# A change to a kernel

A Trainium2 kernel in raw Bass. Each change is traced through the code before it is run; then its result is given, and at the end why.

## The inputs

From the reference program:

~~~python
kernel_name = 'mk_decoder_postln_d4_seqx_r8_9a095b'
~~~

The reference program's inputs, by name, type and shape:

~~~text
x: float32 [16, 128, 128]
ctx_1024: float32 [16, 128, 128]
mask_BxSxS2_ik1: int32 [16, 128, 128]
mask_BxS2_if1: int32 [16, 128]
L0_attn_W_ih: float32 [80, 128]
L0_attn_W_hh: float32 [80, 20]
L0_attn_b_ih: float32 [80]
L0_attn_b_hh: float32 [80]
L0_attn_W_mu: float32 [3, 20]
L0_attn_b_mu: float32 [3]
L0_attn_W_sig: float32 [1, 20]
L0_attn_b_sig: float32 [1]
L0_xattn_Wq: float32 [128, 128]
L0_xattn_bq: float32 [128]
L0_xattn_Wk: float32 [128, 128]
L0_xattn_bk: float32 [128]
L0_xattn_Wv: float32 [128, 128]
L0_xattn_bv: float32 [128]
L0_xattn_Wo: float32 [128, 128]
L0_xattn_bo: float32 [128]
L0_ffn_g_info: float32 [12, 2, 128]
L0_ffn_W_qkv: float32 [128, 384]
L0_ffn_W_proj: float32 [128, 128]
L0_ffn_b_proj: float32 [128]
L1_attn_Wqkv: float32 [384, 128]
L1_attn_bqkv: float32 [384]
L1_attn_Wout: float32 [128, 128]
L1_attn_bout: float32 [128]
L1_attn_gamma: float32 [128]
L1_attn_beta: float32 [128]
L1_xattn_Wq: float32 [128, 128]
L1_xattn_bq: float32 [128]
L1_xattn_Wk: float32 [128, 128]
L1_xattn_bk: float32 [128]
L1_xattn_Wv: float32 [128, 128]
L1_xattn_bv: float32 [128]
L1_ffn_ln1_g: float32 [128]
L1_ffn_ln1_b: float32 [128]
L1_ffn_w1: float32 [512, 128]
L1_ffn_b1: float32 [512]
L1_ffn_ln2_g: float32 [512]
L1_ffn_ln2_b: float32 [512]
L1_ffn_w2: float32 [128, 512]
L1_ffn_b2: float32 [128]
L2_attn_q_w1: float32 [128, 512]
L2_attn_q_b1: float32 [512]
L2_attn_q_w2: float32 [512, 128]
L2_attn_q_b2: float32 [128]
L2_attn_k_w1: float32 [128, 512]
L2_attn_k_b1: float32 [512]
L2_attn_k_w2: float32 [512, 128]
L2_attn_k_b2: float32 [128]
L2_attn_v_w1: float32 [128, 512]
L2_attn_v_b1: float32 [512]
L2_attn_v_w2: float32 [512, 128]
L2_attn_v_b2: float32 [128]
L2_attn_proj_w: float32 [128, 128]
L2_attn_proj_b: float32 [128]
L2_xattn_Wq: float32 [128, 128]
L2_xattn_bq: float32 [128]
L2_xattn_Wk: float32 [128, 128]
L2_xattn_bk: float32 [128]
L2_xattn_Wv: float32 [128, 128]
L2_xattn_bv: float32 [128]
L2_xattn_Wo: float32 [128, 128]
L2_xattn_bo: float32 [128]
L2_ffn_ln1_g: float32 [128]
L2_ffn_ln1_b: float32 [128]
L2_ffn_w1: float32 [512, 128]
L2_ffn_b1: float32 [512]
L2_ffn_ln2_g: float32 [512]
L2_ffn_ln2_b: float32 [512]
L2_ffn_w2: float32 [128, 512]
L2_ffn_b2: float32 [128]
L3_attn_Wq: float32 [128, 128]
L3_attn_bq: float32 [128]
L3_attn_Wk: float32 [128, 8]
L3_attn_bk: float32 [8]
L3_attn_Wv: float32 [128, 8]
L3_attn_bv: float32 [8]
L3_attn_Wo: float32 [128, 128]
L3_attn_bo: float32 [128]
L3_xattn_ln_m_g: float32 [128]
L3_xattn_ln_m_b: float32 [128]
L3_xattn_ln_l_g: float32 [128]
L3_xattn_ln_l_b: float32 [128]
L3_xattn_Wq: float32 [128, 1024]
L3_xattn_Wkv: float32 [128, 2048]
L3_xattn_Wout: float32 [1024, 128]
L3_ffn_Wg: float32 [8, 128]
L3_ffn_W1: float32 [8, 512, 128]
L3_ffn_b1: float32 [8, 512]
L3_ffn_Wo: float32 [128, 256]
L3_ffn_bo: float32 [128]
~~~

## The kernel

This version passes the check below. Parts that the changes do not touch are left out, as marked.

~~~python
import math
from contextlib import ExitStack
import numpy as np
import concourse.bass as bass
from concourse import mybir
F32 = mybir.dt.float32
BF16 = mybir.dt.bfloat16
I32 = mybir.dt.int32
ACT = mybir.ActivationFunctionType
ALU = mybir.AluOpType
AXX = mybir.AxisListType.X
BATCH, TOK, DIM, HEADS = 16, 128, 128, 16
# ... lines 13 to 17 left out
FF = 512
# ... lines 19 to 23 left out
SCALE = 1.0 / math.sqrt(HD)
# ... lines 25 to 43 left out
W_REST = Columns(("x2", 512), ("mqa", 512), ("mqa_turned", 256), ("ff2_up", FF), ("ff2_down", FF))
# ... lines 45 to 50 left out
ROWS = Columns(("g_query", 128), ("lin_g", 128), ("lin_b", 128), ("ff1_bo", 128), ("ff2_g1", 128), ("ff2_b1", 128), ("ff2_g2", FF),
               ("ff2_b2", FF), ("ff2_up", FF), ("ff2_down", 128), ("moe_bo", 128), ("mu_b", 4))
COLS = Columns(("mlp_up", 12), ("mlp_down", 2), ("lat_mg", 1), ("lat_mb", 1), ("lat_lg", 1), ("lat_lb", 1),
               ("ff1_g1", 1), ("ff1_b1", 1), ("ff1_g2", 4), ("ff1_b2", 4))
CONST = Columns(("ident", 128), ("rel", 128), ("tri", 128), ("triT", 128), ("causal", 128),
                ("cos", 128), ("sin", 128), ("headmask", HEADS), ("tilemask", 4), ("foldmask", 4), ("blockmask", 128),
                ("regsel", 128), ("notreg", 1), ("regscale", 1), ("minushalf", 16),
                ("step", 128), ("earlier", 64), ("seqmask", BATCH), ("second", 1))
VAUG = slice(0, 512)
ARENA = 11200
ATT = Columns(("kept", 512), ("x", 128), ("c", 128), ("xcT", 128), ("qT", 128), ("kT", 128),
              ("wide", 512), ("P", 2048), ("PT", 2048), ("O", 128), ("OnT", 128), ("r", 128),
              ("m", 16), ("rec", 16), ("stats", 8), ("mv", 4), ("rstd", 1), ("m2", 4),
              ("regq", REG_ROWS))
QKV_KEPT = ATT.size
KEPT_END = QKV_KEPT + PAIRS * 384
assert KEPT_END + 1792 <= ARENA
MLP_SEQS = 4
MLP_GROUPS = BATCH // MLP_SEQS
MLP_TOK = MLP_SEQS * TOK
MLP = Columns(("kept", 512), ("xT", 2 * MLP_TOK), ("G", 6 * FF))
assert MLP.size <= QKV_KEPT
LAT = Columns(("n", 256), ("nT", 256), ("qT", 1024), ("kT", 2048),
              ("V", 2 * XH * XD), ("P", 2048), ("PT", 2048), ("O", 1024), ("r", 128),
              ("m", 16), ("rec", 16), ("stats", 16), ("mv", 4), ("rstd", 4))
MOE = Columns(("sig", 768), ("t", 1024), ("acc", 512), ("accT", 512), ("base", 256), ("r", 256), ("stats", 12), ("mv", 4),
              ("rstd", 2))
MOE_AT = LAT.at["kT"][0]
assert MOE_AT + MOE.size <= LAT.at["PT"][0]
FF1 = Columns(("xn", 128), ("xnT", 128), ("u", FF), ("uT", FF), ("xb", 128), ("r", 128), ("stats", 18), ("mv", 6),
# ... lines 81 to 87 stand in the diff
LIN_AT = QKV_KEPT + 1344
assert LIN_AT + LIN.size <= ARENA
for c in (ATT, MLP, LAT):
    assert c.size <= ARENA
def decoder(nc, x_tok, x_T, ctx_tok, ctx_T, mask, mask_row, w_early, w_late, w_last, w_rest, bias, cols, rows,
            const, out, last=S_MOE):
    ctx = ExitStack()
    with ctx:
        def sb(name, shape, dt=F32):
            return ctx.enter_context(nc.sbuf_tensor(name, shape, dt))
        def sem(name):
            return ctx.enter_context(nc.semaphore(name))
        x_all = sb("x_all", [128, BATCH, DIM])
        xT_all = sb("xT_all", [128, BATCH, TOK])
        ctx_all = xT_all
        ctxT_all = sb("ctxT_all", [128, BATCH, TOK])
        maskadd = sb("maskadd", [128, BATCH, TOK], BF16)
        WA = sb("WA", [128, max(W_EARLY.size, W_LATE.size)])
        WB = sb("WB", [128, W_REST.size])
        bias3 = sb("bias3", [128, 128 * BIAS_COLS], BF16)
        minus_round = sb("minus_round", [128, 1])
        plus_round = sb("plus_round", [128, 1])
        half_b = sb("half_b", [128, 128], BF16)
        R = sb("R", [128, ROWS.size])
        C = sb("C", [128, CONST.size])
        arena = [sb(f"arena{s}", [128, ARENA]) for s in range(2)]
        ident_b = sb("ident_b", [128, 128], BF16)
        causal_b = sb("causal_b", [128, 128], BF16)
        ones_b = sb("ones_b", [128, 128], BF16)
# ... lines 117 to 119 left out
        small = sb("small", [128, 112])
# ... lines 121 to 131 left out
        ps = [[ctx.enter_context(nc.psum_tensor(f"ps{s}_{k}", [128, 512], F32)) for k in range(4)]
              for s in range(2)]
        ident = C[:, CONST("ident")]
# ... lines 135 to 218 left out
        lin_s = sem("lin_s")
        lin_sm = sem("lin_sm")
        lin_relu = sem("lin_relu")
        lin_tri = sem("lin_tri")
        lin_oT = sem("lin_oT")
        lin_oT_sb = sem("lin_oT_sb")
        lin_o = sem("lin_o")
        lin_div = sem("lin_div")
        lin_on = sem("lin_on")
        lin_on_sb = sem("lin_on_sb")
        lin_yread = sem("lin_yread")
        h_sb = sem("h_sb")
        mid_var = sem("mid_var")
        mid_rstd = sem("mid_rstd")
        f_ready = sem("f_ready")
        f_fold = sem("f_fold")
        f_sums = sem("f_sums")
        f_var = sem("f_var")
        f_rstd = sem("f_rstd")
        f_xb = sem("f_xb")
        f_xn = sem("f_xn")
        f_xnT = sem("f_xnT")
        f_xnT_sb = sem("f_xnT_sb")
        f_up = sem("f_up")
        f_act = sem("f_act")
        f_uT = sem("f_uT")
        f_uT_sb = sem("f_uT_sb")
        f_y = sem("f_y")
# ... lines 247 to 253 stand in the diff
        mlp_ps = sem("mlp_ps")
        mlp_act = sem("mlp_act")
        mlp_out = sem("mlp_out")
        kept_sb = sem("kept_sb")
        w_qk = sem("w_qk")
        w_qk_sb = sem("w_qk_sb")
        w_s = sem("w_s")
        w_m = sem("w_m")
        w_e = sem("w_e")
        w_T = sem("w_T")
        w_Tsb = sem("w_Tsb")
        l_q = sem("l_q")
        l_qsb = sem("l_qsb")
        l_k = sem("l_k")
        l_ksb = sem("l_ksb")
        l_v = sem("l_v")
        l_vsb = sem("l_vsb")
        l_s = sem("l_s")
        l_sub = sem("l_sub")
        l_exp = sem("l_exp")
        l_rec = sem("l_rec")
        l_T = sem("l_T")
        l_Tsb = sem("l_Tsb")
        l_o = sem("l_o")
        l_osb = sem("l_osb")
        l_osum = sem("l_osum")
        ytail_read = sem("ytail_read")
        gate_ps = sem("gate_ps")
# ... lines 282 to 306 left out
        def rstd(pool, wait_sem, done_sem, run, i, s, cols, n=1, d=0):
            pool.wait_ge(wait_sem, nth(run, i, s + d))
            nc.gpsimd.tensor_tensor(v_(s, cols, "rstd", 0, n), v_(s, cols, "mv", 1, 2 * n - 1)[:, ::2] if n > 1
                                    else v_(s, cols, "mv", 1, 1),
                                    cst("minushalf")[:, 0:n], ALU.pow).then_inc(done_sem, 1)
        def stats(dve, s, cols, src, width=128, at=0):
            nc.vector.bn_stats(v_(s, cols, "stats", 0, 6), src)
            dve.drain()
            nc.vector.bn_aggr(v_(s, cols, "mv", at, 2), v_(s, cols, "stats", 0, 6))
# ... lines 316 to 318 left out
        def norm(dve, s, cols, dst, src, at=0):
            return nc.vector.tensor_scalar(dst, src, v_(s, cols, "mv", 2 * at, 1),
                                           v_(s, cols, "rstd", at, 1), ALU.subtract, ALU.mult)
        def norm_affine(dve, s, cols, dst, src, gamma, beta, at=0):
            nc.vector.scalar_tensor_tensor(dst, src, v_(s, cols, "mv", 2 * at, 1), R[:, ROWS(gamma)],
                                           ALU.subtract, ALU.mult)
            dve.drain()
            return nc.vector.scalar_tensor_tensor(dst, dst, v_(s, cols, "rstd", at, 1), R[:, ROWS(beta)],
# ... lines 327 to 342 left out
        def tail_stats(dve, run, i, s, cols, y, x=None):
# ... lines 344 to 346 left out
            stats(dve, s, cols, v_(s, cols, "r")).then_inc(var_ok, 1)
# ... lines 348 to 350 left out
        def transpose_x(pe, sub, i, s, cols, src="x", bank=0):
            pe.wait_ge(staged, nth(staged_run[sub], i, s))
            nc.tensor.transpose(ps[s][bank][:, 0:128], v_(s, cols, src), ident).then_inc(xT_ps, 1)
# ... lines 354 to 378 left out
        def has(n):
            return 0 <= n < BATCH
# ... lines 381 to 404 left out
        def satt_pool(pool, sub, kind):
# ... lines 406 to 421 left out
            def finish(n):
                pool.wait_ge(var_ok, of_run(tail_run[sub], n))
                nc.gpsimd.tensor_tensor(v_(n % 2, ATT, "rstd"), v_(n % 2, ATT, "mv", 1, 1), cst("minushalf")[:, 0:1],
                                        ALU.pow).then_inc(rstd_ok, 1)
            def side(n):
                nc.gpsimd.tensor_scalar(side_of(n), side_T[:, 1, :], cst("seqmask")[:, n:n + 1], None,
                                        ALU.mult).then_inc(side_ok, 1)
            if sub == S_REG:
                pool.wait_ge(sim_mid, 5)
                side(0)
                side(1)
            for k in att_steps():
                if sub == S_MQA and has(k + 1):
                    wides(k + 1)
                if has(k - 2):
                    finish(k - 2)
                    if sub == S_X0 and k - 2 >= BATCH - 2:
                        sim_product(pool, k - BATCH)
                if sub != S_MQA and has(k + 2):
                    wides(k + 2)
                if sub == S_REG and has(k + 4):
                    side(k + 4)
                if sub == S_REG and k in (0, 1):
                    reg_queries(pool, k + 2)
        def satt_pe(pe, sub, kind, W, name, bias_name, mask_kind, out_w=384, out_name=None):
            out_name = out_name or name
            a, st = att_run[sub], st_run[sub]
            def rows(t):
                return slice(32 * t, 32 * t + 32)
            def keys_of(n):
                return kept_of(sub, n, 1) if kind == "kept" else v_(n % 2, ATT, "kT")
            def entered(n):
                if sub == S_X0:
                    pe.wait_ge(var_ok, of_run(tail_run[S_LSTM], BATCH - 2 + n))
# ... lines 456 to 462 stand in the diff
                pe.wait_ge(seq_done, ready(sub, n))
                if n < 2:
                    entered(n)
                nc.tensor.transpose(x_part(sub, n), x_all[:, n, :], ident).then_inc(xT_ps, 1)
            def front_qk(n):
                if kind == "kept":
                    return
                pe.wait_ge(xT_sb, of_run(xt_run[sub], n))
                xT = v_(n % 2, ATT, "xcT")
                parts = [(name, 0, xT), (name, 128, ctxT_all[:, n, :] if kind == "cross" else xT)]
                if sub == S_MQA:
                    parts += [("mqa_turned", 0, xT), ("mqa_turned", 128, xT)]
                for m, (w, of, src) in enumerate(parts):
                    o = ps[n % 2][1][:, 128 * m:128 * m + 128]
                    nc.tensor.matmul(o, W[:, name_cols(w, of, 128)], src, start=True, stop=False,
                                     skip_group_check=True)
                    mm = nc.tensor.matmul(o, bias3[:, BIAS(w, of, 128)], ones_b[:, :], start=False, stop=True,
                                          skip_group_check=True)
                mm.then_inc(qkv_ps, 1)
            def front_v(n):
                if kind == "kept":
                    return
                o = v_part(sub, n)
                nc.tensor.matmul(o, ctxT_all[:, n, :] if kind == "cross" else v_(n % 2, ATT, "xcT"),
                                 W[:, name_cols(name, 256, 128)], start=True, stop=False, skip_group_check=True)
                add_bias(o, bias_name, 256, 128).then_inc(qkv_ps, 1)
            def scores(n):
                z = n % 2
# ... lines 491 to 505 left out
                elif n == 1:
                    if sub == S_MQA:
                        pe.wait_ge(f_var, LIN_STEPS + F1_STEPS + f2_count(BATCH + F2_R - 1))
# ... lines 509 to 576 left out
            def heads_T(n):
                s = n % 2
                pe.wait_ge(oT_sb, of_run(a, n))
                for t in range(GROUPS):
                    mm = nc.tensor.transpose(ps[s][3][:, t * 128:(t + 1) * 128],
                                             v_(s, ATT, "P", OT + 128 * t, 128), ident)
                mm.then_inc(o_ps, 1)
            def turned(n):
                pe.wait_ge(o_sb, of_run(a, n))
                to = ps[(n + 1) % 2][0][:, 256:384]
                if sub != S_REG:
                    nc.tensor.transpose(to, v_(n % 2, ATT, "O"), ident).then_inc(on_ps, 1)
                    return
                pe.wait_ge(reg_om, n + 1)
                nc.tensor.matmul(to, v_(n % 2, ATT, "O"), ident, start=True, stop=False, skip_group_check=True)
# ... lines 592 to 616 left out
            def reg_turn(n):
                pe.wait_ge(reg_e, n + 1)
                nc.tensor.transpose(ps[n % 2][1][:, 128:128 + REG_ROWS], reg_(n, "x")[0:REG_ROWS, :],
                                    ident[0:REG_ROWS, 0:REG_ROWS]).then_inc(reg_T, 1)
# ... lines 621 to 672 left out
        def satt_act(act, sub, kind):
            a, st = att_run[sub], st_run[sub]
            for k in att_steps():
# ... lines 676 to 682 left out
                if has(k):
                    for m, t in enumerate(T_ORDER):
                        act.wait_ge(sT_ps, of_run(st, k, GROUPS, m + 1))
                        nc.scalar.activation(v_(s, ATT, "PT", 512 * t, 512), ps[s][t][:, :], ACT.Exp,
                                             scale=SCALE).then_inc(pT_sb, 1)
# ... lines 688 to 716 left out
                if sub == S_REG and has(n):
                    act.wait_ge(reg_m, n + 1)
                    nc.scalar.activation(reg_(n, "x")[0:REG_ROWS, :], ps[n % 2][1][0:REG_ROWS, 0:128], ACT.Exp,
                                         bias=reg_(n, "m2", 1)[0:REG_ROWS, :], scale=SCALE,
# ... lines 721 to 728 left out
        def satt_dve(dve, sub, kind):
# ... lines 730 to 752 left out
            def divided(n):
# ... lines 754 to 757 left out
                nc.vector.reciprocal(rec, o[:, :, HD:HD + 1].rearrange("p h d -> p (h d)"))
# ... lines 759 to 765 left out
            def added(n):
# ... lines 767 to 772 left out
                stats(dve, n % 2, ATT, r).then_inc(var_ok, 1)
# ... lines 774 to 776 left out
            def reg_masked(n):
                m2 = v_(n % 2, ATT, "m2")
                nc.vector.reciprocal(m2[0:REG_ROWS, 3:4], m2[0:REG_ROWS, 1:2])
# ... lines 780 to 827 left out
        def loads(sp):
# ... lines 829 to 837 left out
            sp.dma_start(R[:, :], rows).then_inc(loaded, 16)
# ... lines 839 to 855 left out
        TERN = (("ff1_up", 0), ("ff1_down", 1), ("ff2_up", 2), ("ff2_down", 3))
# ... lines 857 to 859 left out
        def abs_act(act, n):
# ... lines 861 to 863 left out
            nc.scalar.activation(abs_out[:, 256 * half:256 * half + 256], W_of(name, 256 * half, 256), ACT.Abs,
                                 accum_out=small[:, SUMS[half] + k:SUMS[half] + k + 1])
            act.drain()
            act.sem_inc(w_sum, 1)
        def mean_pe(pe):
            pe.wait_ge(w_sum, 2 * len(TERN))
            for half, at in enumerate(SUMS):
                mm = nc.tensor.matmul(ps[1][1][:, 0:4], ones_f[:, :], small[:, at:at + 4], start=half == 0, stop=half == 1)
# ... lines 872 to 901 left out
        def const_dve(dve):
            dve.wait_ge(const_in, 32)
            nc.vector.tensor_copy(ident_b[:, :], ident)
# ... lines 905 to 907 left out
        def mean_dve(dve, n):
            mean, inv, back = small[:, 4:8], small[:, 8:12], small[:, 12:16]
            if n == 0:
                g = R[:, ROWS("g_query")]
# ... lines 912 to 914 left out
            if n == 1:
                nc.vector.tensor_reduce(small[:, 16:32], gsq[:, :].rearrange("p (h d) -> p h d", d=HD), AXX, ALU.add)
# ... lines 917 to 919 left out
            elif n == 3:
                nc.vector.reciprocal(inv, mean)
            else:
                nc.vector.reciprocal(back, inv).then_inc(w_mean, 1)
# ... lines 924 to 936 left out
        def start_pool(pool):
# ... lines 938 to 958 left out
            nc.gpsimd.tensor_tensor(small[:, 32:48], small[:, 16:32], cst("minushalf"), ALU.pow)
            pool.drain()
            gap()
            g3 = R[:, ROWS("g_query")].rearrange("p (h d) -> p h d", d=HD)
            nc.gpsimd.tensor_tensor(g3, g3, small[:, 32:48].unsqueeze(2).broadcast_to([128, HEADS, HD]), ALU.mult)
            for name, k in TERN:
# ... lines 965 to 971 left out
                quarters(lambda t, r, w: nc.gpsimd.tensor_scalar(t, w, small[:, 8 + k:9 + k], ROUND, ALU.mult, ALU.add))
                quarters(lambda t, r, w: nc.gpsimd.tensor_scalar(t, t, ROUND + 1.0, ROUND - 1.0, ALU.min, ALU.max))
                if k < 2:
                    quarters(lambda t, r, w: nc.gpsimd.tensor_scalar(r, t, -ROUND, small[:, 12 + k:13 + k], ALU.add,
# ... lines 976 to 1006 left out
        def fold_dve(dve, n):
# ... lines 1008 to 1021 left out
            if n == 10:
                dve.wait_ge(f_sums, 4)
                bo = R[:, ROWS("ff1_bo")]
# ... lines 1025 to 1035 left out
        def lstm_pe(pe):
# ... lines 1037 to 1084 left out
            nc.tensor.transpose(ps[0][1][:, 0:16], scan_t[:, 4, :], ident[0:16, 0:16])
            nc.tensor.transpose(ps[0][1][:, 16:32], scan_t[:, 5, :], ident[0:16, 0:16]).then_inc(scan_ps, 1)
        def lstm_act(act):
            for g in range(TOK):
# ... lines 1089 to 1096 left out
                nc.scalar.activation(tanh_c[:, :], cell, ACT.Tanh, scale=0.5).then_inc(cell_tanh, 1)
# ... lines 1098 to 1100 left out
            nc.scalar.activation(scan_t[:, 3, :], scan_t[:, 3, :], ACT.Exp, scale=-1.0).then_inc(scan_exp, 1)
        def lstm_dve(dve):
# ... lines 1103 to 1123 left out
            nc.vector.tensor_tensor(z, ms_bank[0:BATCH, :].rearrange("p (t n) -> p t n", n=4),
                                    R[0:BATCH, ROWS("mu_b")].unsqueeze(1).broadcast_to([BATCH, TOK, 4]), ALU.add)
# ... lines 1126 to 1147 left out
        def pos_pool(pool):
# ... lines 1149 to 1158 left out
            def body(i, ahead):
                for s in range(2):
                    rstd(pool, mid_var, mid_rstd, mid_run[S_LSTM], i, s, ATT)
                for s in range(2):
                    rstd(pool, var_ok, rstd_ok, tail_run[S_LSTM], i, s, ATT)
# ... lines 1164 to 1166 left out
        def pos_act(act):
            def front(i, d):
                for s in range(2):
# ... lines 1170 to 1175 left out
                    nc.scalar.activation(v_(s, ATT, "P", 0, 128), v_(s, ATT, "P", 0, 128), ACT.Exp,
                                         scale=mu_cols[:, 1, bass.ds(b, 1)]).then_inc(pos_w, 1)
# ... lines 1178 to 1188 left out
        def pos_pe(pe):
            with pe.Fori(0, PAIRS) as i:
                for s in range(2):
                    pe.wait_ge(pos_masked, nth(0, i, s))
                    nc.tensor.transpose(ps[s][0][:, 0:128], v_(s, ATT, "P", 128, 128), ident).then_inc(pos_T, 1)
# ... lines 1194 to 1198 left out
        def pos_dve(dve):
# ... lines 1200 to 1204 left out
            def body(i, ahead):
                for s in range(2):
                    dve.wait_ge(pos_sq, nth(0, i, s))
                    nc.vector.tensor_scalar(v_(s, ATT, "mv", 1, 1), v_(s, ATT, "m2", 0, 1), 1e-24, None,
                                            ALU.max).then_inc(mid_var, 1)
                for s in range(2):
                    dve.wait_ge(mid_rstd, nth(mid_run[S_LSTM], i, s))
                    dve.wait_ge(y_ps, nth(tail_run[S_LSTM], i, s))
                    nc.vector.scalar_tensor_tensor(v_(s, ATT, "r"), ps[s][1][:, 0:128], v_(s, ATT, "rstd"),
                                                   x_of(i, s), ALU.mult, ALU.add)
                    dve.drain()
                    stats(dve, s, ATT, v_(s, ATT, "r")).then_inc(var_ok, 1)
# ... lines 1217 to 1230 left out
        def sim_turn(pe, g, bank):
            pe.wait_ge(seq_done, ready(S_REG, 4 * g + 3))
            for q in range(4):
                mm = nc.tensor.transpose(bank[:, 128 * q:128 * q + 128], x_all[:, 4 * g + q, :], ident)
# ... lines 1235 to 1255 left out
        def sim_pe(pe):
# ... lines 1257 to 1266 left out
            nc.tensor.transpose(sim_bank[0:16, 0:128], small[:, 48:64], ident).then_inc(sim_rows, 1)
            pe.wait_ge(sim_mid, 2)
            nc.tensor.transpose(sim_bank[0:2, 128:144], small[0:16, 64:66], ident[0:16, 0:16]).then_inc(sim_rows, 1)
            pe.wait_ge(sim_mid, 3)
            nc.tensor.matmul(sim_bank[:, 144:146], ones_f[0:2, :], small[0:2, 68:70], start=True, stop=True,
                             skip_group_check=True).then_inc(sim_rows, 1)
            pe.wait_ge(sim_mid, 4)
            for side in range(2):
                mm = nc.tensor.transpose(sim_bank[:, 256 + 128 * side:384 + 128 * side],
                                         sides[:, side, :, :].rearrange("p t c -> p (t c)"), ident)
# ... lines 1277 to 1309 left out
        def sim_product(pool, g):
# ... lines 1311 to 1313 left out
            nc.gpsimd.tensor_tensor(heads(sim_(g, "dot")), heads(sim_(g, "q")),
                                    R[:, ROWS("g_query")].unsqueeze(1).broadcast_to([128, 4, 128]),
# ... lines 1316 to 1333 left out
        def sim_dve(dve):
# ... lines 1335 to 1339 left out
            def cosines(h):
# ... lines 1341 to 1343 left out
                nc.vector.reciprocal(y, y)
# ... lines 1345 to 1361 left out
            sim = small[:, 48:64]
# ... lines 1363 to 1366 left out
            nc.vector.tensor_reduce(small[0:16, 64:65], sim_bank[0:16, REG:TOK], AXX, ALU.max)
            nc.vector.tensor_reduce(small[0:16, 65:66], sim_bank[0:16, REG:TOK], AXX, ALU.min)
            dve.drain()
            nc.vector.tensor_scalar(small[0:16, 65:66], small[0:16, 65:66], -1.0, None, ALU.mult).then_inc(sim_mid, 1)
            dve.wait_ge(sim_rows, 2)
            nc.vector.tensor_reduce(small[0:2, 67:68], sim_bank[0:2, 128:144], AXX, ALU.max)
            dve.drain()
            nc.vector.tensor_scalar(small[0:2, 68:70], ident[0:2, 0:2], small[0:2, 67:68], None, ALU.mult).then_inc(sim_mid, 1)
            dve.wait_ge(sim_rows, 3)
            nc.vector.tensor_copy(small[:, 70:72], sim_bank[:, 144:146])
            dve.drain()
            nc.vector.tensor_tensor(small[:, 72:73], small[:, 70:71], small[:, 71:72], ALU.add)
            dve.drain()
            nc.vector.reciprocal(small[:, 73:74], small[:, 72:73])
            dve.drain()
            nc.vector.tensor_scalar(sim, sim, small[:, 71:72], small[:, 73:74], ALU.add, ALU.mult)
            dve.drain()
            pos = small[:, 80:96]
# ... lines 1385 to 1393 left out
            nc.vector.tensor_scalar(small[:, 96:112], pos4[:, 0, :], 1.0, None, ALU.add)
            dve.drain()
            nc.vector.tensor_copy(pos4[:, 0, :], small[:, 96:112])
# ... lines 1397 to 1406 left out
        def wide_pool(pool):
# ... lines 1408 to 1417 left out
            def body(i, ahead):
                if ahead:
                    stage(i, 2)
                for s in range(2):
                    rstd(pool, var_ok, rstd_ok, tail_run[S_X1], i, s, ATT)
            pairs(pool, stage, body)
        def wide_pe(pe):
            ones3 = ones_b[:, :]
            def front_x(i, d):
                for s in range(2):
                    pe.wait_ge(staged, nth(staged_run[S_X1], i, s + d))
                    nc.tensor.transpose(ps[s][2][:, 0:128], v_(s, ATT, "x"), ident).then_inc(xT_ps, 1)
# ... lines 1430 to 1441 left out
            def body(i, ahead):
# ... lines 1443 to 1449 left out
                for s in range(2):
                    pe.wait_ge(w_e, nth(0, i, s))
                    nc.tensor.transpose(ps[s][3][:, 0:128], v_(s, ATT, "P", 0, 128), ident).then_inc(w_T, 1)
# ... lines 1453 to 1464 left out
        def wide_act(act):
# ... lines 1466 to 1473 left out
            def body(i, ahead):
                for s in range(2):
                    act.wait_ge(w_m, nth(0, i, s))
                    nc.scalar.activation(v_(s, ATT, "P", 0, 128), ps[s][2][:, 0:128], ACT.Exp, scale=WSCALE,
# ... lines 1478 to 1488 left out
        def wide_dve(dve):
            with dve.Fori(0, PAIRS) as i:
# ... lines 1491 to 1496 left out
                for s in range(2):
                    dve.wait_ge(w_e, nth(0, i, s))
                    nc.vector.reciprocal(v_(s, ATT, "m2", 3, 1), v_(s, ATT, "m2", 1, 1))
# ... lines 1500 to 1504 left out
                    stats(dve, s, ATT, v_(s, ATT, "r")).then_inc(var_ok, 1)
# ... lines 1506 to 1508 left out
        F1_STEPS = F1_X + BATCH + F1_R
# ... lines 1510 to 1516 left out
        def ff1_pool(pool):
            def with_bias(n):
                pool.wait_ge(seq_done, ready(S_FF1, n))
                nc.gpsimd.tensor_tensor(f1_(n, "xb"), x_all[:, n, :], R[:, ROWS("ff1_bo")], ALU.add).then_inc(f_xb, 1)
            pool.wait_ge(f_fold, 8)
            for k in f1_steps():
# ... lines 1523 to 1525 left out
                pool.wait_ge(f_var, LIN_STEPS + f1_count(k))
                nc.gpsimd.tensor_tensor(f1_(k, "rstd", 0, taken), f1_(k, "mv", 1, 2 * taken - 1)[:, ::2],
# ... lines 1528 to 1530 left out
        def ff1_pe(pe):
            def turned_u(n):
                pe.wait_ge(f_act, n + 1)
                for t in range(4):
                    mm = nc.tensor.transpose(ps[n % 2][1][:, 128 * t:128 * t + 128], f1_(n, "u", 128 * t, 128), ident)
                mm.then_inc(f_uT, 1)
            def up(n):
# ... lines 1538 to 1541 left out
                add_bias(o, "ff1_up").then_inc(f_up, 1)
            def turned_x(n):
                pe.wait_ge(f_xn, n + 1)
                nc.tensor.transpose(ps[n % 2][2][:, 0:128], f1_(n, "xn"), ident).then_inc(f_xnT, 1)
            def down(n):
                pe.wait_ge(f_uT_sb, n + 1)
                if n + 2 >= BATCH:
                    pe.wait_ge(f_var, LIN_STEPS + f1_count(n - 1))
# ... lines 1550 to 1564 left out
        def ff1_act(act):
            for k in f1_steps():
# ... lines 1567 to 1570 left out
                if 0 <= n < BATCH:
                    act.wait_ge(f_up, n + 1)
                    nc.scalar.activation(f1_(n, "u"), ps[n % 2][0][:, :], ACT.Gelu).then_inc(f_act, 1)
                n = k + F1_XN
                if 0 <= n < BATCH:
                    act.wait_ge(f_xnT, n + 1)
                    nc.scalar.activation(f1_(n, "xnT"), ps[n % 2][2][:, 0:128], ACT.Identity,
                                         bias=bcols[:, COLS("ff1_b1")], scale=bcols[:, COLS("ff1_g1")]).then_inc(f_xnT_sb, 1)
        def ff1_dve(dve):
            for k in f1_steps():
                now, was = k, k - 1
                taken = 1 if k < 0 else 2 if k == 0 else 3
                if 0 <= k < BATCH:
                    dve.wait_ge(f_act, k + 1)
                    nc.vector.bn_stats(f1_(now, "stats", 6, 6), f1_(k, "u"))
                n = k + F1_X
                if 0 <= n < BATCH:
                    dve.wait_ge(seq_done, ready(S_FF1, n))
                    nc.vector.bn_stats(f1_(now, "stats", 0, 6), x_all[:, n, :])
                if k > -F1_X:
                    dve.wait_ge(f_rstd, LIN_STEPS + f1_count(was))
                n = k + F1_XN
                if 0 <= n < BATCH:
                    nc.vector.tensor_scalar(f1_(n, "xn"), x_all[:, n, :], f1_(was, "mv", 0, 1), f1_(was, "rstd", 0, 1),
                                            ALU.subtract, ALU.mult).then_inc(f_xn, 1)
                n = k - F1_R
                if 0 <= n < BATCH:
                    dve.wait_ge(f_y, BATCH + n + 1)
                    dve.wait_ge(f_xb, BATCH + n + 1)
                    nc.vector.scalar_tensor_tensor(f1_(n, "r"), ps[n % 2][3][:, 0:128], f1_(was, "rstd", 1, 1),
                                                   f1_(n, "xb"), ALU.mult, ALU.add)
                n = k - F1_OUT
                if 0 <= n < BATCH:
                    nc.vector.tensor_scalar(x_all[:, n, :], f1_(n, "r"), f1_(was, "mv", 4, 1), f1_(was, "rstd", 2, 1),
                                            ALU.subtract, ALU.mult).then_inc(seq_done, 1)
                n = k - F1_R
                if 0 <= n < BATCH:
                    dve.drain()
                    nc.vector.bn_stats(f1_(now, "stats", 12, 6), f1_(n, "r"))
                if k > BATCH:
                    continue
                dve.drain()
                for m in range(taken):
                    nc.vector.bn_aggr(f1_(now, "mv", 2 * m, 2), f1_(now, "stats", 6 * m, 6))
                dve.drain()
                v = f1_(now, "mv", 1, 2 * taken - 1)[:, ::2]
                nc.vector.tensor_scalar(v, v, LN_EPS, None, ALU.add).then_inc(f_var, 1)
        F2_X, F2_H, F2_IN, F2_N, F2_R, F2_OUT = 3, 2, 1, 1, 2, 3
        f2_beta = ps[1][3]
        def f2_(n, name, of=0, width=None):
            c = FF2(name, of, width)
            return arena[n % 2][:, QKV_KEPT + c.start:QKV_KEPT + c.stop]
        def f2_steps():
            return range(-F2_X, BATCH + F2_OUT)
        def f2_count(k):
            return k + F2_X + 1
        def f2_scales(k):
            return k + F2_H + 1
        def ff2_pool(pool):
            for k in f2_steps():
                if k < BATCH + F2_R:
                    taken = 1 if k < 0 else 2 if k < F2_R else 3
                    pool.wait_ge(f_var, LIN_STEPS + F1_STEPS + f2_count(k))
                    nc.gpsimd.tensor_tensor(f2_(k, "rstd", 0, taken), f2_(k, "mv", 1, 2 * taken - 1)[:, ::2],
                                            cst("minushalf")[:, 0:taken], ALU.pow).then_inc(f_rstd, 1)
                if has(k):
                    pool.wait_ge(g_mid, k + 1)
                    nc.gpsimd.tensor_tensor(f2_(k, "n"), f2_(k, "n"), R[:, ROWS("ff2_g2")], ALU.mult).then_inc(g_gain, 1)
                    pool.wait_ge(seq_done, ready(S_FF2, k))
                    nc.gpsimd.tensor_tensor(f2_(k, "xb"), x_all[:, k, :], R[:, ROWS("ff2_down")], ALU.add).then_inc(f_xb, 1)
# ... lines 1641 to 1647 stand in the diff
                for t in range(4):
                    mm = nc.tensor.transpose(ps[1][n % 2][:, 128 * t:128 * t + 128], f2_(n, "n", 128 * t, 128), ident)
                mm.then_inc(f_uT, 1)
            def down(n):
                pe.wait_ge(f_uT_sb, BATCH + n + 1)
                y, nbT = ps[1][2][:, 128 * (n % 2):128 * (n % 2) + 128], f2_(n, "nbT").bitcast(BF16)
                for t in range(4):
                    mm = nc.tensor.matmul(y, nbT[:, 128 * t:128 * t + 128], tern_down[:, t, :], start=t == 0, stop=t == 3,
                                          skip_group_check=True)
                mm.then_inc(f_y, 1)
            def turned_h(n):
# ... lines 1659 to 1669 stand in the diff
            for k in f2_steps():
                n = k - 1
                if has(n):
                    act.wait_ge(f_var, LIN_STEPS + F1_STEPS + f2_count(n))
                    nc.scalar.activation(f2_(n, "n"), f2_(n, "u"), ACT.Identity, scale=-1.0,
                                         bias=f2_(n, "mv", 2, 1)).then_inc(g_mid, 1)
                n = k - F2_R
                if has(n):
                    act.wait_ge(f_uT, BATCH + n + 1)
                    nc.scalar.activation(f2_(n, "nbT").bitcast(BF16), ps[1][n % 2][:, :], ACT.Identity, scale=-1.0,
# ... lines 1680 to 1687 stand in the diff
                    nc.scalar.activation(f2_(n, "h"), f2_(n, "h"), ACT.Identity, bias=plus_round[:, 0:1],
                                         scale=f2_(k, "scale", 0, 1)).then_inc(f_xn, 1)
                n = k - F2_N
                if has(n):
                    act.wait_ge(g_scale, f2_scales(k))
                    nc.scalar.activation(f2_(n, "n"), f2_(n, "n"), ACT.Identity, bias=plus_round[:, 0:1],
                                         scale=f2_(k, "scale", 1, 1)).then_inc(g_n, 1)
                n = k + F2_H
                if has(n):
# ... lines 1697 to 1725 stand in the diff
                                                   ALU.mult, ALU.add)
                if has(n):
                    dve.wait_ge(g_gain, n + 1)
                    nc.vector.scalar_tensor_tensor(f2_(n, "n"), f2_(n, "n"), f2_(was, "rstd", 1, 1), f2_beta[:, :],
                                                   ALU.mult, ALU.subtract)
                if has(r):
                    dve.wait_ge(f_y, 2 * BATCH + r + 1)
                    dve.wait_ge(f_xb, 2 * BATCH + r + 1)
                    nc.vector.scalar_tensor_tensor(f2_(r, "r"), ps[1][2][:, 128 * (r % 2):128 * (r % 2) + 128],
                                                   f2_(was, "back", 1, 1), f2_(r, "xb"), ALU.mult, ALU.add)
                dve.drain()
                if has(h):
                    nc.vector.tensor_reduce(f2_(now, "peak", 0, 1), f2_(h, "h"), AXX, ALU.max, apply_absolute_value=True)
                if has(n):
                    nc.vector.tensor_reduce(f2_(now, "peak", 1, 1), f2_(n, "n"), AXX, ALU.max, apply_absolute_value=True)
                if has(out):
                    nc.vector.tensor_scalar(x_all[:, out, :], f2_(out, "r"), f2_(was, "mv", 4, 1), f2_(was, "rstd", 2, 1),
                                            ALU.subtract, ALU.mult).then_inc(seq_done, 1)
                a, b = (0 if has(h) else 1), (2 if has(n) else 1)
                if a < b:
                    dve.drain()
                    nc.vector.tensor_scalar(f2_(now, "unit", a, b - a), f2_(now, "peak", a, b - a), 1e-5, 1.0 / 127.0,
                                            ALU.max, ALU.mult)
                if has(r):
# ... lines 1750 to 1756 stand in the diff
                    continue
                dve.drain()
                for m in range(taken):
                    nc.vector.bn_aggr(f2_(now, "mv", 2 * m, 2), f2_(now, "stats", 6 * m, 6))
                dve.drain()
                v = f2_(now, "mv", 1, 2 * taken - 1)[:, ::2]
                nc.vector.tensor_scalar(v, v, LN_EPS, None, ALU.add).then_inc(f_var, 1)
        LIN_STEPS = BATCH + 1
        ACT_BANKS, DVE_BANKS = (1, 2, 3), (0,)
        s_bank, qkv_bank, x_bank, oT_bank, o_bank = ps[1], ps[0][3], ps[0][2], ps[0][1], ps[0][0]
        def lin_(n, name, of=0, width=None):
            c = LIN(name, of, width)
            return arena[n % 2][:, LIN_AT + c.start:LIN_AT + c.stop]
        def lin_PT(t):
            c = LIN("PT", 512 * (t % 2), 512)
            return arena[t // 2][:, LIN_AT + c.start:LIN_AT + c.stop]
        def lin_V(n):
            return arena[n % 2][:, VAUG].rearrange("p (h d) -> p h d", h=HEADS)
        def lin_steps():
            return range(-3, BATCH + 4)
        def lin_count(k):
            return k - 1
        def lin_moments(k):
            return (0 if seq(k - 2) else 1), (2 if seq(k - 3) else 1)
        def seq(n):
            return 0 <= n < BATCH
        def lin_pool(pool):
            for k in lin_steps():
                n = k + 1
                if seq(n):
# ... lines 1787 to 1796 left out
                if a < b:
                    pool.wait_ge(f_var, lin_count(k))
                    nc.gpsimd.tensor_tensor(lin_(k, "rstd", a, b - a), lin_(k, "mv", 2 * a + 1, 2 * (b - a) - 1)[:, ::2],
                                            cst("minushalf")[:, 0:b - a], ALU.pow).then_inc(f_rstd, 1)
                n = k - 2
                if seq(n):
                    nc.gpsimd.tensor_tensor(lin_(n, "xb"), x_all[:, n, :], R[:, ROWS("lin_b")], ALU.add).then_inc(f_xb, 1)
        def lin_pe(pe):
# ... lines 1805 to 1817 left out
            def turned_o(n):
                pe.wait_ge(lin_oT_sb, n + 1)
                for t in range(GROUPS):
                    mm = nc.tensor.transpose(o_bank[:, 128 * t:128 * t + 128], lin_(n, "OT", 128 * t, 128), ident)
# ... lines 1822 to 1836 left out
            def normed_T(n):
# ... lines 1838 to 1840 left out
                nc.tensor.transpose(x_bank[:, 0:128], lin_(n, "O"), ident).then_inc(lin_on, 1)
# ... lines 1842 to 1860 left out
            def turned_x(n):
# ... lines 1862 to 1866 left out
                nc.tensor.transpose(oT_bank[:, 0:128], x_all[:, n, :], ident).then_inc(lin_xT, 1)
# ... lines 1868 to 1910 left out
        def lin_dve(dve):
            o_heads = o_bank[:, :].rearrange("p (h d) -> p h d", d=PAD)
            for k in lin_steps():
# ... lines 1914 to 1923 left out
                if seq(r):
                    dve.wait_ge(f_xb, r + 1)
                    nc.vector.scalar_tensor_tensor(lin_(r, "r"), lin_(r, "yg"), lin_(k - 1, "rstd", 0, 1), lin_(r, "xb"),
# ... lines 1927 to 1933 left out
                if seq(y):
                    dve.wait_ge(f_y, y + 1)
                    nc.vector.bn_stats(lin_(k, "stats", 0, 6), y_bank)
# ... lines 1937 to 1941 left out
                if seq(r):
                    nc.vector.bn_stats(lin_(k, "stats", 6, 6), lin_(r, "r"))
                if seq(o):
                    nc.vector.reciprocal(lin_(o, "rec"), lin_(o, "rec"))
                if seq(y):
                    nc.vector.bn_aggr(lin_(k, "mv", 0, 2), lin_(k, "stats", 0, 6))
# ... lines 1948 to 1952 left out
                if seq(r):
                    nc.vector.bn_aggr(lin_(k, "mv", 2, 2), lin_(k, "stats", 6, 6))
                if seq(y):
                    nc.vector.scalar_tensor_tensor(lin_(y, "yg"), y_bank, lin_(k, "mv", 0, 1), R[:, ROWS("lin_g")],
                                                   ALU.subtract, ALU.mult).then_inc(lin_yread, 1)
                if seq(done):
                    nc.vector.tensor_scalar(x_all[:, done, :], lin_(done, "r"), lin_(k - 1, "mv", 2, 1),
                                            lin_(k - 1, "rstd", 1, 1), ALU.subtract, ALU.mult).then_inc(seq_done, 1)
                a, b = lin_moments(k)
                dve.drain()
                if a < b:
                    v = lin_(k, "mv", 2 * a + 1, 2 * (b - a) - 1)[:, ::2]
                    nc.vector.tensor_scalar(v, v, LN_EPS, None, ALU.add).then_inc(f_var, 1)
# ... lines 1966 to 1972 left out
        def mlp_pe(pe):
            def front(g):
                if g > 0:
                    pe.wait_ge(group_T_sb, MLP_GROUPS + g)
                for q in range(MLP_SEQS):
                    mm = nc.tensor.transpose(xT_bank[:, 128 * q:128 * q + 128], x_all[:, MLP_SEQS * g + q, :], ident)
# ... lines 1979 to 2013 left out
        def mlp_act_(act):
# ... lines 2015 to 2018 left out
            for g in range(MLP_GROUPS):
                for n in range(12):
# ... lines 2021 to 2024 left out
                    nc.scalar.activation(mlp_G(n), up_banks[k % 3][:, :], ACT.Gelu,
# ... lines 2026 to 2044 left out
        XSCALE = 1.0 / math.sqrt(XD)
# ... lines 2046 to 2057 left out
        def lat_pool(pool):
# ... lines 2059 to 2065 left out
            def tail(i, s):
                z = (s + 1) % 2
                rstd(pool, var_ok, rstd_ok, tail_run[S_LAT], i, z, LAT, 1, s - 1 - z)
# ... lines 2069 to 2076 left out
            def step(i, s, before=True, after=True, ahead=True):
# ... lines 2078 to 2081 left out
                if ahead:
                    rstd(pool, mid_var, mid_rstd, mid_run[S_LAT], i, s, LAT, 2, 2)
# ... lines 2084 to 2091 left out
            for s in range(2):
                rstd(pool, mid_var, mid_rstd, mid_run[S_LAT], 0, s, LAT, 2)
# ... lines 2094 to 2099 left out
        def lat_pe(pe):
            def turn(i, s, d):
                z = (s + d) % 2
                pe.wait_ge(h_sb, nth(0, i, s + d))
                for k in range(2):
                    mm = nc.tensor.transpose(chunk_bank("n")[:, 128 * k:128 * k + 128], v_(z, LAT, "n", 128 * k, 128), ident)
# ... lines 2106 to 2140 left out
            def turned(i, s, u):
                for x in range(2):
                    pe.wait_ge(l_sub, nth(0, i, s, 8, 2 * u + x + 1))
                    for c in range(4):
                        mm = nc.tensor.transpose(score_bank(u, x)[:, 128 * c:128 * c + 128],
                                                 P_of(s, u, x)[:, 128 * c:128 * c + 128], ident)
# ... lines 2147 to 2240 left out
        def lat_act(act):
            def queries(i, s, d, hf):
                z = (s + d) % 2
                act.wait_ge(l_q, nth(0, i, s + d, 2, hf + 1))
                nc.scalar.activation(v_(z, LAT, "qT", 512 * hf, 512), chunk_bank(f"q{hf}")[:, :], ACT.Copy,
                                     scale=-XSCALE).then_inc(l_qsb, 1)
            def exps(i, s, d, u):
                z = (s + d) % 2
                for x in range(2):
                    act.wait_ge(l_exp, nth(0, i, s + d, 8, 2 * u + x + 1))
                    for j in range(2):
                        at = 4 * u + 2 * x + j
                        nc.scalar.activation(P_of(z, u, x)[:, 256 * j:256 * j + 256],
                                             score_bank(u, x)[:, 256 * j:256 * j + 256], ACT.Exp, scale=-1.0,
# ... lines 2255 to 2288 left out
        def lat_dve(dve):
            def moments(i, s, d):
                z = (s + d) % 2
                stat, mv = v_(z, LAT, "stats"), v_(z, LAT, "mv")
                nc.vector.bn_stats(stat[:, 0:6], x_at(ctx_all, i, s + d))
                nc.vector.bn_stats(stat[:, 6:12], x_at(x_all, i, s + d))
# ... lines 2295 to 2326 left out
            def inverse(i, s, d, u, x):
# ... lines 2328 to 2330 left out
                nc.vector.reciprocal(rec, rec).then_inc(l_rec, 1)
# ... lines 2332 to 2336 left out
            def tail(s):
                z = (s + 1) % 2
                dve.drain()
                stats(dve, z, LAT, v_(z, LAT, "r")).then_inc(var_ok, 1)
# ... lines 2341 to 2420 left out
        def moe_pe(pe):
            def turn(n, at=0):
# ... lines 2423 to 2425 left out
                return nc.tensor.transpose(ex_bank[:, 128 * at:128 * at + 128], x_all[:, n, :], ident)
# ... lines 2427 to 2438 left out
            def sums_T(n):
# ... lines 2440 to 2442 left out
                for k in range(2):
                    mm = nc.tensor.transpose(ey_bank[:, 128 * k:128 * k + 128], moe_("acc", n, 256)[:, 128 * k:128 * k + 128],
                                             ident)
# ... lines 2446 to 2473 left out
        def moe_act(act):
# ... lines 2475 to 2477 left out
            def choices(g):
                act.wait_ge(gate_sub, g + 1)
                nc.scalar.activation(choice[:, 32:64], choice[:, 0:32], ACT.Sigmoid)
                nc.scalar.activation(choice[:, 64:96], choice[:, 0:32], ACT.Sigmoid, scale=-1.0).then_inc(gate_exp, 1)
# ... lines 2482 to 2503 left out
        def moe_dve(dve):
# ... lines 2505 to 2512 left out
            def route(g, piece):
# ... lines 2514 to 2527 left out
                elif piece == 3:
                    dve.wait_ge(gate_exp, g + 1)
                    nc.vector.reciprocal(down, down)
# ... lines 2531 to 2534 left out
                elif piece == 5:
                    nc.vector.reciprocal(top, top)
# ... lines 2537 to 2555 left out
                elif piece == 15:
                    nc.vector.reciprocal(top, top)
# ... lines 2558 to 2568 left out
            def base(n):
                nc.vector.scalar_tensor_tensor(moe_("base", n, 128), R[:, ROWS("moe_bo")], comb_sum[:, n:n + 1],
                                               x_all[:, n, :], ALU.mult, ALU.add)
            def added(n):
# ... lines 2573 to 2576 left out
                nc.vector.bn_stats(moe_("stats", n, 6), r)
            def moments(n):
                dve.drain()
                mv = moe_("mv", n, 2)
                nc.vector.bn_aggr(mv, moe_("stats", n, 6))
                dve.drain()
                nc.vector.tensor_scalar(mv[:, 1:2], mv[:, 1:2], LN_EPS, None, ALU.add).then_inc(var_ok, 1)
            def normed(n):
                dve.wait_ge(rstd_ok, of_run(tail_run[S_MOE], n))
                nc.vector.tensor_scalar(x_all[:, n, :], moe_("r", n, 128), moe_("mv", n, 2)[:, 0:1], moe_("rstd", n, 1),
# ... lines 2587 to 2611 left out
        def moe_pool(pool):
            def finish(n):
                pool.wait_ge(var_ok, of_run(tail_run[S_MOE], n))
                nc.gpsimd.tensor_tensor(moe_("rstd", n, 1), moe_("mv", n, 2)[:, 1:2], cst("minushalf")[:, 0:1],
# ... lines 2616 to 2774 left out
def constants():
# ... lines 2776 to 2780 left out
    row = p.astype(np.float32)
    put("ident", np.eye(128))
    put("rel", row[None, :] / (row[:, None] + np.float32(1)))
# ... lines 2784 to 2788 left out
    freqs = theta[:, None] * row[None, :]
# ... lines 2790 to 2803 left out
    put("step", np.broadcast_to((row + 1) / np.float32(TOK), (128, 128)))
# ... lines 2805 to 2884 left out
~~~

## The check

Each version is built for the chip and then run in the instruction-level simulator with its race detector on. The run must end, and the outputs must be finite and agree with the reference within bounds. A version can fail by a data race, a semaphore race, a deadlock, NaN or inf, wrong values, a read of memory that it has not written, or a refusal by the build. The simulator fills memory that was never written with NaN and refuses most reads of bytes that still belong to an earlier tile.

## Change 1, to the kernel above

~~~diff
--- before.py
+++ after.py
@@ -81,7 +81,7 @@
               ("rstd", 3))
 assert QKV_KEPT + FF1.size <= ARENA
 FF2 = Columns(("h", 128), ("hbT", 64), ("u", FF), ("n", FF), ("nbT", FF // 2), ("xb", 128), ("r", 128), ("stats", 18),
-              ("mv", 6), ("rstd", 3), ("peak", 2), ("unit", 2), ("scale", 2), ("back", 2))
+              ("mv", 6), ("rstd", 3), ("peak", 2), ("unit", 2), ("scale", 2), ("back", 2), ("diag", 128))
 assert QKV_KEPT + FF2.size <= ARENA
 LIN = Columns(("xT", 128), ("e", 256), ("f", 256), ("wide", 512), ("PT", 1024), ("OT", 512), ("O", 128), ("OnT", 128),
               ("rec", 16), ("xb", 128), ("yg", 128), ("r", 128), ("stats", 12), ("mv", 4), ("rstd", 2))
@@ -247,7 +247,8 @@
         g_mid = sem("g_mid")
         g_gain = sem("g_gain")
         g_scale = sem("g_scale")
-        g_in = sem("g_in")
+        g_row = sem("g_row")
+        g_diag = sem("g_diag")
         g_n = sem("g_n")
         group_T = sem("group_T")
         group_T_sb = sem("group_T_sb")
@@ -456,7 +457,7 @@
                 elif sub == S_X2 and n == 1:
                     pe.wait_ge(y_read, of_run(st_run[S_SELF2], BATCH - 2))
                 elif sub == S_MQA and n == 0:
-                    pe.wait_ge(g_in, BATCH)
+                    pe.wait_ge(f_act, 2 * BATCH)
             def front_x(n):
                 if kind == "kept":
                     return
@@ -1641,7 +1642,15 @@
         def ff2_pe(pe):
             def up(n):
                 pe.wait_ge(f_xnT_sb, BATCH + n + 1)
+                if n > 1:
+                    pe.wait_ge(f_act, BATCH + n - 1)
                 nc.tensor.matmul(ps[0][n % 2][:, :], f2_(n, "hbT").bitcast(BF16), tern_up[:, :], start=True,
+                                 stop=False)
+            def up_bias(n):
+                if n == 0:
+                    pe.wait_ge(g_row, 1)
+                pe.wait_ge(g_diag, n + 1)
+                nc.tensor.matmul(ps[0][n % 2][:, :], f2_(n, "diag"), R[:, ROWS("ff2_up")], start=False,
                                  stop=True).then_inc(f_up, 1)
             def turned_n(n):
                 pe.wait_ge(g_n, n + 1)
@@ -1659,11 +1668,14 @@
                 pe.wait_ge(f_xn, BATCH + n + 1)
                 nc.tensor.transpose(ps[0][2][:, 128 * (n % 2):128 * (n % 2) + 128], f2_(n, "h"), ident).then_inc(f_xnT, 1)
             for k in f2_steps():
+                if has(k - F2_R):
+                    turned_n(k - F2_R)
                 if has(k + F2_IN):
                     up(k + F2_IN)
                 if has(k - F2_R):
-                    turned_n(k - F2_R)
                     down(k - F2_R)
+                if has(k + F2_IN):
+                    up_bias(k + F2_IN)
                 if has(k + F2_H):
                     turned_h(k + F2_H)
         def ff2_act(act):
@@ -1680,8 +1692,12 @@
                                          bias=plus_round[:, 0:1]).then_inc(f_uT_sb, 1)
                 n = k + F2_IN
                 if has(n):
-                    act.wait_ge(g_in, n + 1)
-                    nc.scalar.activation(f2_(n, "u"), f2_(n, "u"), ACT.Gelu).then_inc(f_act, 1)
+                    act.wait_ge(f_up, BATCH + n + 1)
+                    act.wait_ge(f_var, LIN_STEPS + F1_STEPS + f2_count(k - 1))
+                    if n > 1:
+                        act.wait_ge(g_mid, n - 1)
+                    nc.scalar.activation(f2_(n, "u"), ps[0][n % 2][:, :], ACT.Gelu,
+                                         scale=f2_(k - 1, "back", 0, 1)).then_inc(f_act, 1)
                 n = k + F2_H
                 if has(n):
                     act.wait_ge(g_scale, f2_scales(k))
@@ -1697,29 +1713,26 @@
                     act.wait_ge(f_xnT, BATCH + n + 1)
                     nc.scalar.activation(f2_(n, "hbT").bitcast(BF16), ps[0][2][:, 128 * (n % 2):128 * (n % 2) + 128],
                                          ACT.Identity, bias=minus_round[:, 0:1]).then_inc(f_xnT_sb, 1)
+                    nc.scalar.activation(f2_(n, "diag"), ident, ACT.Copy,
+                                         scale=f2_(k, "scale", 0, 1)).then_inc(g_diag, 1)
         def ff2_dve(dve):
             nc.vector.tensor_copy(f2_beta[:, :], R[:, ROWS("ff2_b2")])
+            row = R[:, ROWS("ff2_up")]
+            nc.vector.tensor_scalar(row, row, small[:, 10:11], None, ALU.mult).then_inc(g_row, 1)
             for k in f2_steps():
                 now, was = k, k - 1
                 taken = 1 if k < 0 else 2 if k < F2_R else 3
-                h, u_in, n, r, out = k + F2_H, k + F2_IN, k - F2_N, k - F2_R, k - F2_OUT
-                if has(k):
-                    dve.wait_ge(f_act, BATCH + k + 1)
-                    nc.vector.bn_stats(f2_(now, "stats", 6, 6), f2_(k, "u"))
+                h, n, r, out = k + F2_H, k - F2_N, k - F2_R, k - F2_OUT
                 if has(k + F2_X):
                     dve.wait_ge(seq_done, ready(S_FF2, k + F2_X))
                     nc.vector.bn_stats(f2_(now, "stats", 0, 6), x_all[:, k + F2_X, :])
                 if k > -F2_X:
                     dve.wait_ge(f_rstd, LIN_STEPS + F1_STEPS + f2_count(was))
                 if has(h):
+                    if h > 1:
+                        dve.wait_ge(f_xnT, BATCH + h - 1)
                     nc.vector.scalar_tensor_tensor(f2_(h, "h"), x_all[:, h, :], f2_(was, "mv", 0, 1),
                                                    R[:, ROWS("ff2_g1")], ALU.subtract, ALU.mult)
-                if has(u_in):
-                    dve.wait_ge(f_up, BATCH + u_in + 1)
-                    if u_in >= 2:
-                        dve.wait_ge(g_mid, u_in - 1)
-                    nc.vector.scalar_tensor_tensor(f2_(u_in, "u"), ps[0][u_in % 2][:, :], f2_(was, "back", 0, 1),
-                                                   R[:, ROWS("ff2_up")], ALU.mult, ALU.add).then_inc(g_in, 1)
                 if has(h):
                     dve.drain()
                     nc.vector.scalar_tensor_tensor(f2_(h, "h"), f2_(h, "h"), f2_(was, "rstd", 0, 1), R[:, ROWS("ff2_b1")],
@@ -1750,7 +1763,13 @@
                     nc.vector.bn_stats(f2_(now, "stats", 12, 6), f2_(r, "r"))
                 if a < b:
                     dve.drain()
+                    if has(k):
+                        dve.wait_ge(g_diag, k + 1)
                     nc.vector.reciprocal(f2_(now, "scale", a, b - a), f2_(now, "unit", a, b - a)).then_inc(g_scale, 1)
+                if has(k):
+                    dve.wait_ge(f_act, BATCH + k + 1)
+                    nc.vector.bn_stats(f2_(now, "stats", 6, 6), f2_(k, "u"))
+                if a < b:
                     nc.vector.tensor_tensor(f2_(now, "back", a, b - a), f2_(now, "unit", a, b - a), small[:, 14 + a:14 + b],
                                             ALU.mult)
                 if k >= BATCH + F2_R:
~~~

### Trace

1. The hunks in order.
 - FF2 gains a `diag` field of 128 columns at its end.
 - `g_in` is replaced by `g_row` and `g_diag`.
 - The `S_MQA` n == 0 entry wait becomes `f_act` ≥ 2*BATCH = 32.
 - PE `up` becomes an open group (`stop=False`) on `ps[0][n%2]` with a new `f_act` wait. `up_bias` closes it with an fp32 matmul of `diag` and the `ff2_up` row.
 - PE order per step becomes turned_n(k-2), up(k+1), down(k-2), up_bias(k+1), turned_h(k+2).
 - ACT Gelu reads PSUM directly, with scale `back(k-1)`.
 - ACT writes `diag` after `hbT`.
 - DVE scales the row once, loses the `u` evacuation with its `f_up` and `g_mid` waits, gains waits on `f_xnT` and `g_diag`, and takes `bn_stats` of `u` late, before `back`.

2. Space. Old FF2 is 128+64+512+512+256+128+128+18+6+3+8 = 1763 columns; the new one is 1891. The printed ATT fields sum to 6193 plus `REG_ROWS`. The end lies near 8.1K of 11200 columns, and the arena itself does not grow. Columns 1763..1890 overlap LIN's `f` (LIN_AT offset 1344, `f` at 1728..1983) but not FF1, which ends at 1563. LIN's users precede FF1 in PE order, and ACT has waited on later FF1 PE semaphores. The old FF2 already occupied part of the same 384-column kept chunk (1536..1919).

3. Is the algebra the same? PSUM holds hb@tern + diag.T@row' = hb@tern + scale[p]*row'. `inv` is small[8:12] and `back` is small[12:16], its reciprocal, so small[10]*small[14] = 1. The Gelu scale is unit*small[14] and `scale` is 1/unit, so the bias term returns to row*small[10]*small[14] = row. The values agree to fp32 rounding. `unit` is at least 1e-5/127, so its reciprocal is finite and the off-diagonal products are 0.

4. Operands. `diag` is [128,128] fp32 and the row is [128,512] fp32: output 512 columns, one bank. A bf16 matmul starts the group and an fp32 one closes it; both write fp32 PSUM. Between them PE runs only `down` in `ps[1][2]`, a different bank, so its start does not clear bits of `ps[0][n%2]` (the Trainium skill's PSUM page limits the clear to the output's bank). ACT Copy with a [128,1] scale pointer fits `func(scale*in+bias)`; the skill's activation table page allows scale as a per-partition SBUF pointer.

5. First trips of FF2, k from -3 to 18. At k=-2 DVE writes scale(-2) and `g_scale`=1; ACT scales h(0), PE turns it, ACT makes hbT(0) and diag(0), `g_diag`=1. At k=-1 PE up(0) needs `f_xnT_sb` 17, then up_bias(0) needs `g_row` 1 and `g_diag` 1. `f_up` becomes 17. Gelu(0) needs `f_up` 17 and `f_var` of step -2. `back(-2)` is written before that `f_var` increment on DVE, so it is present.

6. Can PE overwrite `ps[0][n%2]` while ACT reads it? up(n) waits `f_act` BATCH+n-1, the count after Gelu(n-2). For n=2 that is 17, Gelu(0). ACT reads only after up_bias, whose increment is attached to the closing matmul. Ordered on both sides.

7. Can Gelu(n) overwrite `u(n-2)` early? At ACT step k=n-1 it waits `f_var` of step k-1 = n-2, which follows DVE's `bn_stats(u(n-2))` and a drain, and `g_mid` n-1, the read by ACT's own mid operation. FF1 leftovers under u(0): the `f_var` wait lies past all FF1 DVE work, and `f_up` lies past all FF1 PE work. Both old readers are covered.

8. `back` slot k%2: DVE step k overwrites back(k-2), which Gelu(k) reads at ACT step k-1. DVE now waits `f_act` BATCH+k+1 just before the write, which is exactly Gelu(k). For k ≥ 16 only column 1 is written, and its reader is DVE.

9. `scale` slot k%2: the last reader of scale(k-2) column 0 is diag(k) at ACT step k-2, counted k+1; the wait is `g_diag` k+1. The n-scale of that step precedes it on ACT. At k=16 `has(k)` is false. The column 1 reader at ACT step 14 is covered through `g_gain` 16, since Pool waited `g_mid` 16 from ACT step 16.

10. `h`: the old cover came through `f_up`, now gone. DVE waits `f_xnT` BATCH+h-1, the count after turned_h(h-2), the last reader of that slot; h = 0 and 1 have no FF2 predecessor. `diag(n)` and `hbT(n)`: ACT step n-2 has passed Gelu(n-1), which waited `f_up` of up_bias(n-1), itself later than PE's reads of slot n-2.

11. Deadlock, middle step k=5.
 - PE turned_n(3) needs ACT step 4. up(6) needs hbT(6) from ACT step 4 and Gelu(4) from ACT step 3. down(3) needs ACT step 5's second item, whose inputs are `f_var` of DVE step 4 and turned_n(3). up_bias(6) needs diag(6) from ACT step 4.
 - ACT's Gelu(6) then runs, followed by h scaling on DVE's `g_scale` of step 5.
 - DVE step 5 needs `f_y` for r=3 (down(3)), `g_diag` 6 from ACT step 3, and Gelu(5) from ACT step 4.
 - turned_h(7) comes after up_bias(6) on PE. Had turned_n stayed behind up_bias nothing would close either; no cycle exists.

12. Last trips. Gelu(15) is at k=14 and brings `f_act` to 32. `g_scale` counts run from k=-2 to 16, 19 in all, matching f2_scales(16)=19. down(15) writes `ps[1][2]` while DVE might read y(14): turned_n(15) needs `g_n` 16, which needs `g_scale` 19, after DVE's y(14) read in step 16. Ordered.

13. MQA entry: `ps[0][0..1]` are now read by ACT, and `f_act` 32 covers them. Earlier ACT reads of `ps[0][2]` are ordered too, since PE waited `f_xnT_sb`. The `f_var` wait at n == 1 still guards DVE's last `ps[1]` reads.

14. Row scaling: DVE writes R's `ff2_up` in place after a long-finished load. PE, the only printed FF2 reader, waits `g_row`. Whether omitted code touches this row or small[10] is not visible; small[10] is also the factor that quantised `tern_up`. `bn_stats(u)` is followed by the drain before `bn_aggr`, because `has(k)` excludes the `continue` steps. One more semaphore than before is used; the total is not printed.

15. No fault was found. The riskiest new access is ACT reading `back(k-1)` while DVE reuses that slot two steps later; `dve.wait_ge(f_act, BATCH + k + 1)` before the `back` write closes it. The forecast is that the version should pass, with residual doubt in omitted lines and builder checks.

Verdict before the run: it passes the check (chance of passing: 85 in 100).

### Result

The version passed the check.

## Why change 1 passed

A near version failed with a data race:

~~~text
RaceCondition: Single-core race (core 0)
WRITE(arena0) without proper synchronization with prior op READ(arena0) which is PE instruction #6458, but this WRITE is only synchronized with PE instructions through #6457.
Prior Instruction I-9766 :  PE Matmult wait:S[f_xn]>=17 out=[dt.float32@ps0_2_set:[[512, 128], [1, 128]]] in=[dt.float32@C_set:[[1403, 128], [1, 128]], dt.float32@arena0_set+6273:[[11200, 128], [1, 128]]] start_tensor_calc=True stop_tensor_calc=True is_transpose=True tile_size=(128, 128) tile_position=(0, 0)  update:S[f_xnT]++1
[cut]
~~~

From that version to this one:

~~~diff
--- before.py
+++ after.py
@@ -1694,4 +1694,7 @@
                 if has(n):
                     act.wait_ge(f_up, BATCH + n + 1)
+                    act.wait_ge(f_var, LIN_STEPS + F1_STEPS + f2_count(k - 1))
+                    if n > 1:
+                        act.wait_ge(g_mid, n - 1)
                     nc.scalar.activation(f2_(n, "u"), ps[0][n % 2][:, :], ACT.Gelu,
                                          scale=f2_(k - 1, "back", 0, 1)).then_inc(f_act, 1)
@@ -1727,4 +1730,6 @@
                     dve.wait_ge(f_rstd, LIN_STEPS + F1_STEPS + f2_count(was))
                 if has(h):
+                    if h > 1:
+                        dve.wait_ge(f_xnT, BATCH + h - 1)
                     nc.vector.scalar_tensor_tensor(f2_(h, "h"), x_all[:, h, :], f2_(was, "mv", 0, 1),
                                                    R[:, ROWS("ff2_g1")], ALU.subtract, ALU.mult)
@@ -1759,10 +1764,13 @@
                 if a < b:
                     dve.drain()
-                    nc.vector.tensor_tensor(f2_(now, "back", a, b - a), f2_(now, "unit", a, b - a), small[:, 14 + a:14 + b],
-                                            ALU.mult)
+                    if has(k):
+                        dve.wait_ge(g_diag, k + 1)
                     nc.vector.reciprocal(f2_(now, "scale", a, b - a), f2_(now, "unit", a, b - a)).then_inc(g_scale, 1)
                 if has(k):
                     dve.wait_ge(f_act, BATCH + k + 1)
                     nc.vector.bn_stats(f2_(now, "stats", 6, 6), f2_(k, "u"))
+                if a < b:
+                    nc.vector.tensor_tensor(f2_(now, "back", a, b - a), f2_(now, "unit", a, b - a), small[:, 14 + a:14 + b],
+                                            ALU.mult)
                 if k >= BATCH + F2_R:
                     continue
~~~

The easiest break is the reuse of `h`. The old DVE step k=-1 waited `f_up` ≥ 17, and on PE `up(0)` follows `turned_h(0)`, so h(2) at k=0 was safe. The change removes that evacuation and its wait. The line that replaces it is `dve.wait_ge(f_xnT, BATCH + h - 1)`: 17 for h=2, the count `turned_h(0)` raises.

The near version lacks it. Its message shows a PE transpose that waits `f_xn` ≥ 17 (`BATCH + 0 + 1`), reads `arena0` at 6273 with `ident`, and increments `f_xnT`: this is `turned_h(0)`. The writer is not named; likely it is DVE's first `scalar_tensor_tensor` into `f2_(2, "h")`. Before it, DVE has waited in FF2 only on `seq_done` and `f_rstd`, and the near version's `f_act` wait comes later in the step.

The near version also lacked the waits before Gelu and `scale`, and wrote `back` before the `f_act` wait. The run stopped at `h`, so those faults are not run. The rule is in the message and in the architecture page: engines run in parallel and only a semaphore orders them, so a write needs a wait that covers the last read on another engine.

On a chip. No chip run of this version is shown, and a pass in the simulator leaves that open.

The trace in hindsight. The forecast was right. Step 10 decided it: `DVE waits f_xnT BATCH+h-1`, recounted as 17 for h=2, equals `turned_h(0)`. Steps 7, 8 and 9 rightly close the other three places where the near version differs: Gelu(n) on `g_mid` n-1, `back` on `f_act` 16+k+1, and `scale` on `g_diag` k+1. Step 15 names `back` as riskiest; the near run failed at `h`, which step 10 had already closed. Steps 2, 13 and 14 rest partly on left-out lines: earlier arena users, the scores after entry, other readers of the row, and the semaphore total. The pass settles for the checker the row, the semaphore count and the mixed bf16 and fp32 group.

To carry over. When a change removes a cross-engine evacuation with its wait, list each double-buffered slot that the wait also protected on that engine, and find for each a remaining wait whose count reaches the slot's last reader.
